# Second L3 attention step (A1): rescheduling the forward/backward tile work on the scalar and tensor engines around the coarse threshold search

A Trainium2 kernel in raw Bass, reviewed for correctness before it was run.

## The reference

~~~python
import numpy as np
import jax
import jax.numpy as jnp
def _softmax(x, axis=-1):
    return jax.nn.softmax(x, axis=axis)
def _gelu(x):
    return jax.nn.gelu(x, approximate=True)
def _silu(x):
    return jax.nn.silu(x)
def _sigmoid(x):
    return jax.nn.sigmoid(x)
def _layernorm(x, axis=-1, eps=1e-05):
    m = jnp.mean(x, axis=axis, keepdims=True)
    v = jnp.var(x, axis=axis, keepdims=True)
    return (x - m) / jnp.sqrt(v + eps)
def _scatter_add(tgt, idx, src, axis=0):
    return tgt.at[idx].add(src)
def _segment_sum(src, seg, n):
    return jax.ops.segment_sum(src, seg, n)
kernel_name = 'mk_adj_preln_d4_adj_r2_af1c97'
def setup_inputs(seed: int=0):
    np.random.seed(seed)
    _w = jnp.asarray
    def _rec_inputs():
        import jax
        import jax.numpy as jnp
        _gk = jax.random.key(seed)
        x = 7.22e-05 + 1 * jax.random.normal(jax.random.fold_in(_gk, 1), (1354, 256), jnp.float32)
        _w = (1.0 + jnp.arange(1354, dtype=jnp.float32)) ** (-0.5)
        _w = _w / _w.mean()
        _pij = jnp.clip(0.00295421 * _w[:, None] * _w[None, :], 0.0, 1.0)
        _a = jax.random.uniform(jax.random.fold_in(_gk, 2), (1354, 1354)) < _pij
        _a = jnp.logical_or(_a, jnp.eye(1354, dtype=bool))
        _af = _a.astype(jnp.float32)
        _af = _af * jax.random.uniform(jax.random.fold_in(_gk, 3), (1354, 1354), jnp.float32, 0.05, 1)
        adj = _af
        return (x, adj)
    x, adj = _rec_inputs()
    def _L0_gnn_setup():
        import jax, jax.numpy as jnp
        import numpy as np
        N = 8192
        IN_F = 256
        OUT_F = 256
        key = jax.random.key(seed)
        k1, k2, k3, k4, k5 = jax.random.split(key, 5)
        stdv = 1.0 / np.sqrt(OUT_F)
        inp = {'input': jax.random.normal(k1, (N, IN_F), dtype=jnp.float32), 'adj': jax.random.uniform(k2, (N, N), dtype=jnp.float32), 'weight': jax.random.uniform(k3, (IN_F, OUT_F), dtype=jnp.float32, minval=-stdv, maxval=stdv), 'learnable_diag_1': 0.01 * jax.random.normal(k4, (IN_F,), dtype=jnp.float32), 'bias': jax.random.uniform(k5, (OUT_F,), dtype=jnp.float32, minval=-stdv, maxval=stdv)}
        return inp
    _L0_gnn_all = _L0_gnn_setup()
    _L0_gnn_in = {k: v for k, v in _L0_gnn_all.items() if k in ('weight', 'learnable_diag_1', 'bias')}
    del _L0_gnn_all
    def _L1_gnn_setup():
        import jax, jax.numpy as jnp
        import numpy as np
        N = 3072
        D_IN = 256
        D_OUT = 256
        DENSITY = 0.005
        key = jax.random.key(seed)
        ks = jax.random.split(key, 12)
        x = jax.random.normal(ks[0], (N, D_IN), dtype=jnp.float32)
        adj_a = (jax.random.uniform(ks[1], (N, N)) < DENSITY).astype(jnp.float32)
        adj_b = (jax.random.uniform(ks[2], (N, N)) < DENSITY).astype(jnp.float32)
        W_sa = jax.random.normal(ks[3], (D_IN, D_OUT), dtype=jnp.float32) * (1.414 / np.sqrt(D_IN + D_OUT))
        a_sa = jax.random.normal(ks[4], (1, 2 * D_OUT), dtype=jnp.float32) * (1.414 / np.sqrt(1 + 2 * D_OUT))
        stdv = 1.0 / np.sqrt(D_OUT)
        W_gcnb = jax.random.uniform(ks[5], (D_IN, D_OUT), minval=-stdv, maxval=stdv, dtype=jnp.float32)
        b_gcnb = jax.random.uniform(ks[6], (D_OUT,), minval=-stdv, maxval=stdv, dtype=jnp.float32)
        s = 1.0 / np.sqrt(2 * D_IN)
        Wa = jax.random.uniform(ks[7], (1, 2 * D_IN), minval=-s, maxval=s, dtype=jnp.float32)
        ba = jax.random.uniform(ks[8], (1,), minval=-s, maxval=s, dtype=jnp.float32)
        Wb = jax.random.uniform(ks[9], (1, 2 * D_IN), minval=-s, maxval=s, dtype=jnp.float32)
        bb = jax.random.uniform(ks[10], (1,), minval=-s, maxval=s, dtype=jnp.float32)
        return {'x': x, 'adj_a': adj_a, 'adj_b': adj_b, 'W_sa': W_sa, 'a_sa': a_sa, 'W_gcnb': W_gcnb, 'b_gcnb': b_gcnb, 'Wa': Wa, 'ba': ba, 'Wb': Wb, 'bb': bb}
    _L1_gnn_all = _L1_gnn_setup()
    _L1_gnn_in = {k: v for k, v in _L1_gnn_all.items() if k in ('W_sa', 'a_sa', 'W_gcnb', 'b_gcnb', 'Wa', 'ba', 'Wb', 'bb')}
    del _L1_gnn_all
    def _L2_gnn_setup():
        import jax, jax.numpy as jnp
        import numpy as np
        N = 4096
        D = 256
        L = 2
        NEG_SLOPE = 0.01
        def _gat_layer(x, W, adj):
            proj = x @ W
            Wh, Ws = jnp.split(proj, 2, axis=-1)
            scores = Wh @ Ws.T
            a = jax.nn.softmax(scores, axis=-1) * adj
            out = a @ Wh
            out = out + x
            return jax.nn.leaky_relu(out, NEG_SLOPE)
        key = jax.random.key(seed)
        k1, k2, k3 = jax.random.split(key, 3)
        inputs = jax.random.normal(k1, (N, D), dtype=jnp.float32)
        adj = jax.random.randint(k2, (N, N), 0, 2).astype(jnp.float32)
        W_stack = jax.random.normal(k3, (L, D, 2 * D), dtype=jnp.float32) * (1.0 / np.sqrt(D))
        return {'inputs': inputs, 'adj': adj, 'W_stack': W_stack}
    _L2_gnn_all = _L2_gnn_setup()
    _L2_gnn_in = {k: v for k, v in _L2_gnn_all.items() if k in ('W_stack',)}
    del _L2_gnn_all
    def _L3_gnn_setup():
        import jax, jax.numpy as jnp
        import numpy as np
        N, D_IN, D_ATTN, STEPS, P_NUC, TAU = (2048, 256, 64, 2, 0.9, 1.0)
        LN_EPS = 1e-05
        def _xavier(key, shape):
            fan_in, fan_out = (shape[-2], shape[-1])
            lim = np.sqrt(6.0 / (fan_in + fan_out))
            return jax.random.uniform(key, shape, jnp.float32, -lim, lim)
        def _adj_from_feats(Xa, W1, W2, W3):
            Q = Xa @ W1
            K = Xa @ W3
            logits = Q @ W2 @ K.T / TAU
            idx = jnp.argsort(-logits, axis=1)
            vals = jnp.take_along_axis(logits, idx, axis=1)
            csum = jnp.cumsum(jax.nn.softmax(vals, axis=1), axis=1)
            k_i = jnp.sum(csum < P_NUC, axis=1) + 1
            ranks = jnp.arange(logits.shape[1])[None, :]
            keep_sorted = ranks < k_i[:, None]
            inv = jnp.argsort(idx, axis=1)
            keep = jnp.take_along_axis(keep_sorted, inv, axis=1)
            masked = jnp.where(keep, logits, -jnp.inf)
            return jax.nn.softmax(masked, axis=1)
        key = jax.random.key(seed)
        ks = jax.random.split(key, 9)
        return {'X': jax.random.normal(ks[0], (N, D_IN), jnp.float32), 'S': jax.random.uniform(ks[1], (N, N), jnp.float32), 'W1': _xavier(ks[2], (D_IN, D_ATTN)), 'W2': _xavier(ks[3], (D_ATTN, D_ATTN)), 'W3': _xavier(ks[4], (D_IN, D_ATTN)), 'U1': _xavier(ks[5], (STEPS, D_IN, D_IN)), 'U2': _xavier(ks[6], (STEPS, D_IN, D_IN)), 'U3': _xavier(ks[7], (STEPS, D_IN, D_IN)), 'gamma': jnp.ones((D_IN,), jnp.float32), 'beta': jnp.zeros((D_IN,), jnp.float32)}
    _L3_gnn_all = _L3_gnn_setup()
    _L3_gnn_in = {k: v for k, v in _L3_gnn_all.items() if k in ('W1', 'W2', 'W3', 'U1', 'U2', 'U3', 'gamma', 'beta')}
    del _L3_gnn_all
    return {'x': x, 'adj': adj, 'L0_gnn_weight': _L0_gnn_in['weight'], 'L0_gnn_learnable_diag_1': _L0_gnn_in['learnable_diag_1'], 'L0_gnn_bias': _L0_gnn_in['bias'], 'L1_gnn_W_sa': _L1_gnn_in['W_sa'], 'L1_gnn_a_sa': _L1_gnn_in['a_sa'], 'L1_gnn_W_gcnb': _L1_gnn_in['W_gcnb'], 'L1_gnn_b_gcnb': _L1_gnn_in['b_gcnb'], 'L1_gnn_Wa': _L1_gnn_in['Wa'], 'L1_gnn_ba': _L1_gnn_in['ba'], 'L1_gnn_Wb': _L1_gnn_in['Wb'], 'L1_gnn_bb': _L1_gnn_in['bb'], 'L2_gnn_W_stack': _L2_gnn_in['W_stack'], 'L3_gnn_W1': _L3_gnn_in['W1'], 'L3_gnn_W2': _L3_gnn_in['W2'], 'L3_gnn_W3': _L3_gnn_in['W3'], 'L3_gnn_U1': _L3_gnn_in['U1'], 'L3_gnn_U2': _L3_gnn_in['U2'], 'L3_gnn_U3': _L3_gnn_in['U3'], 'L3_gnn_gamma': _L3_gnn_in['gamma'], 'L3_gnn_beta': _L3_gnn_in['beta']}
def reference(x, adj, L0_gnn_weight, L0_gnn_learnable_diag_1, L0_gnn_bias, L1_gnn_W_sa, L1_gnn_a_sa, L1_gnn_W_gcnb, L1_gnn_b_gcnb, L1_gnn_Wa, L1_gnn_ba, L1_gnn_Wb, L1_gnn_bb, L2_gnn_W_stack, L3_gnn_W1, L3_gnn_W2, L3_gnn_W3, L3_gnn_U1, L3_gnn_U2, L3_gnn_U3, L3_gnn_gamma, L3_gnn_beta):
    import jax
    import jax.numpy as jnp
    def _L0_gnn_ref(input, adj, weight, learnable_diag_1, bias):
        import jax, jax.numpy as jnp
        import numpy as np
        N = 8192
        IN_F = 256
        OUT_F = 256
        e1 = jnp.matmul(adj, input)
        e2 = e1 * (learnable_diag_1 + 1.0)
        return jnp.matmul(input - e2, weight) + bias
    def _L1_gnn_ref(x, adj_a, adj_b, W_sa, a_sa, W_gcnb, b_gcnb, Wa, ba, Wb, bb):
        import jax, jax.numpy as jnp
        import numpy as np
        N = 3072
        D_IN = 256
        D_OUT = 256
        DENSITY = 0.005
        type_sum_a = adj_a @ x
        type_sum_b = adj_b @ x
        attn_a = jax.nn.sigmoid(jnp.concatenate([type_sum_a, x], axis=1) @ Wa.T + ba)
        attn_b = jax.nn.sigmoid(jnp.concatenate([type_sum_b, x], axis=1) @ Wb.T + bb)
        h = x @ W_sa
        Hd = h.shape[1]
        s_left = h @ a_sa[0, :Hd]
        s_right = h @ a_sa[0, Hd:]
        scores = s_left[:, None] + s_right[None, :]
        e = jnp.where(adj_a != 0, jnp.exp(-jax.nn.leaky_relu(scores, 0.01)), 0.0)
        attn = e / (jnp.sum(e, axis=1, keepdims=True) + 1e-05)
        x_a = attn @ h
        x_b = adj_b @ (x @ W_gcnb) + b_gcnb
        return jax.nn.sigmoid(attn_a * x_a + attn_b * x_b)
    def _L2_gnn_ref(inputs, adj, W_stack):
        import jax, jax.numpy as jnp
        import numpy as np
        N = 4096
        D = 256
        L = 2
        NEG_SLOPE = 0.01
        def _gat_layer(x, W, adj):
            proj = x @ W
            Wh, Ws = jnp.split(proj, 2, axis=-1)
            scores = Wh @ Ws.T
            a = jax.nn.softmax(scores, axis=-1) * adj
            out = a @ Wh
            out = out + x
            return jax.nn.leaky_relu(out, NEG_SLOPE)
        x = inputs
        for l in range(W_stack.shape[0]):
            x = _gat_layer(x, W_stack[l], adj)
        return x
    def _L3_gnn_ref(X, S, W1, W2, W3, U1, U2, U3, gamma, beta):
        import jax, jax.numpy as jnp
        import numpy as np
        N, D_IN, D_ATTN, STEPS, P_NUC, TAU = (2048, 256, 64, 2, 0.9, 1.0)
        LN_EPS = 1e-05
        def _xavier(key, shape):
            fan_in, fan_out = (shape[-2], shape[-1])
            lim = np.sqrt(6.0 / (fan_in + fan_out))
            return jax.random.uniform(key, shape, jnp.float32, -lim, lim)
        def _adj_from_feats(Xa, W1, W2, W3):
            Q = Xa @ W1
            K = Xa @ W3
            logits = Q @ W2 @ K.T / TAU
            idx = jnp.argsort(-logits, axis=1)
            vals = jnp.take_along_axis(logits, idx, axis=1)
            csum = jnp.cumsum(jax.nn.softmax(vals, axis=1), axis=1)
            k_i = jnp.sum(csum < P_NUC, axis=1) + 1
            ranks = jnp.arange(logits.shape[1])[None, :]
            keep_sorted = ranks < k_i[:, None]
            inv = jnp.argsort(idx, axis=1)
            keep = jnp.take_along_axis(keep_sorted, inv, axis=1)
            masked = jnp.where(keep, logits, -jnp.inf)
            return jax.nn.softmax(masked, axis=1)
        n = X.shape[0]
        S = S + jnp.eye(n, dtype=X.dtype)
        Rf = S / jnp.clip(S.sum(axis=1, keepdims=True), 1e-12)
        Rb = S / jnp.clip(S.sum(axis=0), 1e-12)[:, None]
        Xf, Xb, Xa = (X, X, X)
        Z = jnp.zeros_like(X)
        for s in range(STEPS):
            A = _adj_from_feats(Xa, W1, W2, W3)
            Xf = Rf @ Xf
            Xb = Rb @ Xb
            Xa = A @ Xa
            Z = Z + (Xf @ U1[s] + Xb @ U2[s] + Xa @ U3[s])
        Y = X + Z
        mu = Y.mean(axis=-1, keepdims=True)
        var = Y.var(axis=-1, keepdims=True)
        return (Y - mu) / jnp.sqrt(var + LN_EPS) * gamma + beta
    h = jnp.maximum(_layernorm(x, axis=-1), 0.0)
    x = x + _L0_gnn_ref(h, adj, L0_gnn_weight, L0_gnn_learnable_diag_1, L0_gnn_bias)
    h = jnp.maximum(_layernorm(x, axis=-1), 0.0)
    x = x + _L1_gnn_ref(h, adj, adj, L1_gnn_W_sa, L1_gnn_a_sa, L1_gnn_W_gcnb, L1_gnn_b_gcnb, L1_gnn_Wa, L1_gnn_ba, L1_gnn_Wb, L1_gnn_bb)
    h = jnp.maximum(_layernorm(x, axis=-1), 0.0)
    x = x + _L2_gnn_ref(h, adj, L2_gnn_W_stack)
    h = jnp.maximum(_layernorm(x, axis=-1), 0.0)
    x = x + _L3_gnn_ref(h, adj, L3_gnn_W1, L3_gnn_W2, L3_gnn_W3, L3_gnn_U1, L3_gnn_U2, L3_gnn_U3, L3_gnn_gamma, L3_gnn_beta)
    return x
_drawn_inputs = setup_inputs
def setup_inputs(seed=0):
    import zlib
    import numpy as np
    out = dict(_drawn_inputs(seed))
    spreads = {'L3_gnn_gamma': (1.0, 0.2), 'L3_gnn_beta': (0.0, 0.1)}
    factors = {'L0_gnn_learnable_diag_1': 5.644,
     'L1_gnn_a_sa': 4.005,
     'L1_gnn_b_gcnb': 7.942,
     'L1_gnn_Wa': 3.981,
     'L2_gnn_W_stack': 4.307}
    for name, (base, spread) in spreads.items():
        noise = np.random.default_rng([zlib.crc32(name.encode()), seed]).standard_normal(out[name].shape)
        drawn = base * np.exp(spread * noise) if base else spread * noise
        out[name] = jnp.asarray(drawn.astype(out[name].dtype))
    for name, factor in factors.items():
        out[name] = (out[name] * factor).astype(out[name].dtype)
    return out
~~~

## The kernel before

This version passed the check below.

Parts that the change does not touch are left out, as marked.

~~~python
from contextlib import ExitStack
import concourse.bass as bass
from concourse import mybir
F32 = mybir.dt.float32
F32R = mybir.dt.float32r
U32 = mybir.dt.uint32
ALU = mybir.AluOpType
ACT = mybir.ActivationFunctionType
AX = mybir.AxisListType
P = 128
N = 1354
NT = -(-N // P)
NP = NT * P
D = 256
KB = D // P
BANK = 512
CHUNKS = [(c, min(BANK, N - c)) for c in range(0, N, BANK)]
LN_EPS = 1e-5
SLOPE = 0.01
P_NUC = 0.9
RT = 4
PIECES = [(0, 4), (4, 8), (8, NT)]
BASE_BITS = 0x38000000
TOP_BIT = 26
SEARCH_BITS = 27
COARSE_BITS = {"A0": 5, "A1": 8}
ACT_TILES = 4
T_BANKS = 5
LIFT = 2.0 ** 60
T_FIRST = 2
DVE_TILES = NT - ACT_TILES
PJ = {name: NT * k for k, name in enumerate(["L0", "L1", "L2a", "L2b", "L3q", "L3a"])}
GA = {name: NT * k for k, name in enumerate(["L0", "L1b", "L1a", "L2a", "L2b", "A0", "A1"])}
STR = {name: NT * k for k, name in enumerate(["L2a", "L2b", "A0", "A1"])}
GAL1A = [GA["L1b"] + 2 * t + 2 for t in range(NT)]
GAL1B = [GA["L1b"] + 2 * t + 1 for t in range(NT)]
SCO = {name: NT * k for k, name in enumerate(["L2a", "L2b", "A0", "A1"])}
MSK = {name: NT * k for k, name in enumerate(["L1a", "L2a", "L2b"])}
KEEP = {name: NT * k for k, name in enumerate(["A0", "A1"])}
WPREP = {name: k + 1 for k, name in enumerate(["L0", "L1", "L1r", "L2a", "L2b", "L3q", "L3a"])}
NORM = {name: k + 1 for k, name in enumerate(["L0", "L1", "L2", "L3", "end"])}
def wait(eng, sem, value):
    if isinstance(value, int) and value <= 0:
        return
    eng.wait_ge(sem, value)
def pipeline(eng, *steps, peel=3, first=0, ring=2):
    def turn(t, place, static):
        for lag, step in steps:
            if static and not 0 <= t - lag < NT:
                continue
            step(t - lag, (place - lag) % ring)
    for t in range(first, peel):
        turn(t, t % ring, True)
    if peel < NT:
        assert (NT - peel) % ring == 0
        with eng.Fori(peel, NT - ring + 1, ring) as t:
            for k in range(ring):
                turn(t + k, (peel + k) % ring, False)
    for t in range(NT, NT + max(lag for lag, _ in steps)):
        turn(t, t % ring, True)
def later(step, first):
    def rest(t, place):
        if not isinstance(t, int) or t >= first:
            step(t, place)
    return rest
def each_tile(eng, step):
    with eng.Fori(0, NT, 1) as t:
        step(t)
def build(nc, x, adjT, w0, d0, b0, w_sa, a_sa, w_gc, b_gc, wa, ba, wb, bb, w_l2, w1, w2, w3, u1, u2, u3, gamma,
          beta, out):
    with ExitStack() as ctx:
        def sb(name, shape, dt=F32, at=ctx):
            return at.enter_context(nc.sbuf_tensor(name, shape, dt))
        def sem(name):
            return ctx.enter_context(nc.semaphore(name))
        X = sb("x_rows", [P, NT, D])
        H = sb("h_rows", [P, NT, D])
        Y = sb("y_rows", [P, NT, D])
        with ExitStack() as whole:
            F1 = sb("feat1", [P, NT, D + 3], F32, whole)
            F2 = sb("feat2", [P, NT, D + 1], F32, whole)
        with ExitStack() as whole:
            FG = sb("feat_fb", [P, NT, 2 * D], F32, whole)
        FH = sb("feat_hi", [P, NT, D + 2], F32R)
        FL = sb("feat_lo", [P, NT, D + 2], F32R)
        sb("feat_rest", [P, 16])
        with ExitStack() as whole:
            L1S = sb("e_strip", [P, 2, NP], F32, whole)
            ADJ = sb("adj_strip", [P, 2, NT, P], F32, whole)
        SH = sb("strip_hi_buf", [P, 2, NT, P], F32R)
        SL = sb("strip_lo_buf", [P, 2, NT, P], F32R)
        TMP = sb("tmp", [P, NP])
        with ExitStack() as whole:
            UW = sb("u_weights", [P, KB, 4 * D], F32, whole)
        WH = sb("w_hi_buf", [P, KB, 520], F32R)
        WL = sb("w_lo_buf", [P, KB, 520], F32R)
# ... lines 97 to 130 left out
        with ExitStack() as scope:
            AT = sb("adj_t", [P, NT, NP], F32, scope)
            with ExitStack() as s1:
                SLB = sb("s_left", [P, NP], F32, s1)
# ... lines 135 to 141 left out
            with ExitStack() as s2:
                TH = sb("whs_t_hi", [P, 4, NP], F32R, s2)
                TL = sb("whs_t_lo", [P, 4, NP], F32R, s2)
                QH = sb("q_hi", [P, 2, KB, P], F32R, s2)
                QL = sb("q_lo", [P, 2, KB, P], F32R, s2)
                vrow = sb("vrow", [P, D], F32, s2)
        with ExitStack() as scope:
            E = sb("e_rows", [P, NT, N], F32, scope)
            with ExitStack() as s4:
                TQH = sb("qk_t_hi", [P, 2, NP], F32R, s4)
                TQL = sb("qk_t_lo", [P, 2, NP], F32R, s4)
            with ExitStack() as s5:
                EQ = sb("is_tie", [P, NT, N], mybir.dt.uint8, s5)
                UR = sb("u_rows_fb", [P, 2, 2 * D], F32, s5)
            sb("qk_hold", [P, 4 * NP], F32, scope)
            AQ = sb("aq_hi_lo", [P, 2, P], F32R, scope)
            sb("aq_hold", [P, 2, P], F32, scope)
            VQH = sb("wqk_hi", [P, KB, D], F32R, scope)
            VQL = sb("wqk_lo", [P, KB, D], F32R, scope)
            with ExitStack() as s6:
                UT = sb("u_turned_fb", [P, 2, 4 * KB, P], F32, s6)
            UA = sb("u_rows_a", [P, NT, D], F32, scope)
# ... lines 164 to 168 left out
        SC = ctx.enter_context(nc.psum_tensor("scores", [P, 3 * BANK], F32))
        TP = ctx.enter_context(nc.psum_tensor("turned_ps", [P, 3 * BANK], F32))
        OUT = [ctx.enter_context(nc.psum_tensor(f"out{b}", [P, BANK], F32)) for b in range(2)]
        pbank = [[SC[:, 0:BANK], SC[:, BANK:2 * BANK], SC[:, 2 * BANK:]],
                 [OUT[0][:, :], OUT[1][:, :], TP[:, 2 * BANK:]]]
        TPS = TP[:, 0:NP].rearrange("p (j i) -> p j i", j=NT)
# ... lines 175 to 197 left out
        s_gathered, s_scaled, y_from_h = sem("s_gathered"), sem("s_scaled"), sem("y_from_h")
        t_gathered, t_scaled, t_turned, t_copied, t_product, t_done, flag_read = (sem(n) for n in (
            "t_gathered", "t_scaled", "t_turned", "t_copied", "t_product", "t_done", "flag_read"))
        cand_ready, act_step = sem("cand_ready"), sem("act_step")
        flag_ready, flag_sum = sem("flag_ready"), sem("flag_sum")
# ... lines 203 to 219 left out
        def turned_width(t, r):
            if r % 2:
                return t * P - P, 2 * P
            if isinstance(t, int) and t == NT - 1:
                return t * P, P
            return None, 0
        def turned_products(t, r, banks):
            c, n = turned_width(t, r)
            return [(c, n, pbank[r // 2][1 + k][:, 0:2 * n].rearrange("p (k i) -> p k i", k=2),
                     slice(2 * k, 2 * k + 2)) for k in range(banks if n else 0)]
        def s_half(t):
            bank = pbank[0][t // 2] if t < 6 else TP[:, (t // 2 - 3) * BANK:(t // 2 - 2) * BANK]
            return bank[:, (t % 2) * D:(t % 2 + 1) * D]
        def t_bank(t):
            k = t % T_BANKS
            return [SC, TP][k // 3][:, (k % 3) * BANK:(k % 3 + 1) * BANK]
        t_z, flag_out = TP[:, 2 * BANK:2 * BANK + D], TP[0:1, 2 * BANK + D:2 * BANK + D + 3]
# ... lines 237 to 239 left out
        def _(sp):
# ... lines 241 to 285 left out
            sp.wait_ge(projected, PJ["L3q"] + NT)
            adj_strips(lambda t: [(s_gathered, t - 1)] if t >= 2 else [], range(NT), lambda t: t)
            adj_strips(lambda t: [(s_gathered, NT - 1 + t)], range(T_FIRST), lambda t: NT + t)
            sp.wait_ge(strip_turned, SCO["A0"] + NT)
            sp.dma_start(raw[:, :, 0:D], w_rows(u3[0])).then_inc(ld_w, 16)
            sp.dma_start(raw[:, :, D:2 * D], w_rows(u3[1])).then_inc(ld_w, 16)
            sp.wait_ge(projected, PJ["L3a"] + NT)
            u_weights()
            adj_strips(lambda t: [(t_gathered, t - 1)] if t >= T_FIRST + 2 else [], range(T_FIRST, NT), lambda t: NT + t)
            for k, (t0, t1) in enumerate(PIECES):
                sp.wait_ge(fin, k + 1)
# ... lines 297 to 301 left out
        LD = {}
# ... lines 303 to 307 left out
        def _(pool):
# ... lines 309 to 332 left out
            for name in ("L2a", "L2b"):
                pool.wait_ge(proj_read, PJ[name] + NT)
                pool.wait_ge(proj_hi, PJ[name] + NT)
                pipeline(pool, (0, q_l2(SCO[name])))
            for name, pj in (("A0", "L3q"), ("A1", "L3a")):
                pool.wait_ge(proj_read, PJ[pj] + NT)
                pool.wait_ge(proj_hi, PJ[pj] + NT)
# ... lines 340 to 349 left out
        def _(act):
# ... lines 351 to 374 left out
            def evac(p0, *parts):
                def step(t, r):
                    wait(act, projected, p0 + t + 1)
                    ins = None
                    for part in parts:
                        done = part(t, r)
                        ins = ins if done is None else done
                    ins.then_inc(proj_hi, 1)
                return step
            def project_rows(p0, stage, *parts, peel=7, before=()):
                pipeline(act, (2, turn(p0)), (0, stage), *before, (4, evac(p0, *parts)), peel=peel, ring=RT)
            def turned_part(dst, banks):
                def part(t, r):
                    for c, n, src, which in turned_products(t, r, banks):
                        ins = act.activation(dst(c, n)[:, which, :], src, ACT.Copy)
                    return ins if turned_products(t, r, banks) else None
                return part
            def copy_part(dst, bank, c0, n, scale=None):
                def part(t, r):
                    b = r % 2
                    if scale is None:
                        return act.activation(dst(t), pbank[b][bank][:, c0:c0 + n], ACT.Copy)
                    return act.activation(dst(t), pbank[b][bank][:, c0:c0 + n], ACT.Copy,
# ... lines 398 to 455 left out
                act.activation(U1B[:, t0:t1, :], U1B[:, t0:t1, :], ACT.Sigmoid).then_inc(sig_out, 1)
            root("L2")
            act.wait_ge(x_l1, 1)
            def norm_h(t, r=0):
                act.activation(H[:, bass.ds(t, 1), :], X[:, bass.ds(t, 1), :], ACT.Relu, bias=nmr[:, bass.ds(t, 1)],
                               scale=rstd[:, bass.ds(t, 1)]).then_inc(h_rows, 1)
            for name in ("L2a", "L2b"):
                if name == "L2b":
                    split_w("L2b", WH[:, :, 0:2 * D], raw[:, :, 0:2 * D])
                    act.wait_ge(gather_read, GA["L2a"] + NT)
                act.wait_ge(w_lo, WPREP[name])
                act.wait_ge(gathered, GA[name])
                project_rows(
                    PJ[name], stage_norm(PJ[name]) if name == "L2a" else stage_copy(PJ[name], H), copy_part(lambda t: FH[:, bass.ds(t, 1), 0:D], 0, 0, D),
                    turned_part(lambda c, n: TH[:, :, bass.ds(c, n)], 2),
                    before=[(1, norm_h)] if name == "L2a" else [])
                act.wait_ge(pads, 1)
                act.wait_ge(projected, PJ[name] + NT)
                pipeline(act, (0, exp_l2(SCO[name])), (1, hi_of_tmp(name, [TMP, TMP])))
            act.wait_ge(gathered, GA["L2b"] + NT)
            act.wait_ge(gather_read, GA["L2b"] + NT)
            split_w("L3q", VQH[:, :, :], raw[:, :, 0:D])
            root("L3")
            act.wait_ge(w_lo, WPREP["L3q"])
            project_rows(
                PJ["L3q"], stage_norm(PJ["L3q"]), lambda t, r: act.activation(relu_sum[:, bass.ds(t, 1)], var[:, bass.ds(t, 1)], ACT.Copy),
                turned_part(lambda c, n: TQH[:, :, bass.ds(c, n)], 1), before=[(1, norm_h)])
            def exp_a(s0):
                def step(t, b):
                    wait(act, maxed, s0 + t + 1)
                    act.activation(E[:, bass.ds(t, 1), :], [SC, TP][b][:, 0:N], ACT.Exp, bias=nmax[:, bass.ds(t, 1)],
                                   accum_out=zsum[:, bass.ds(t, 1)]).then_inc(exped, 1)
                return step
            def coarse(name):
                out2 = UA[:, :, :].rearrange("p t d -> p (t d)")
                before = COARSE_BITS["A0"] if name == "A1" else 0
                with act.Fori(0, COARSE_BITS[name], 1) as i:
                    act.wait_ge(cand_ready, i + (before + 1))
                    for k in range(2 * ACT_TILES):
                        t = DVE_TILES + k // 2
                        if k >= 2:
                            act.wait_ge(act_step, i * (2 * ACT_TILES) + (before * 2 * ACT_TILES + k - 1))
                        act.activation(out2[:, (k % 2) * N:(k % 2 + 1) * N], E[:, t, :],
                                       [ACT.Relu, ACT.Sign][k % 2], bias=nudged[:, t:t + 1],
                                       accum_out=[relu_sum, sign_sum][k % 2][:, t:t + 1]).then_inc(act_step, 1)
            def strip_of_turned(name):
                def step(t, b):
                    wait(act, strip_turned, SCO[name] + t + 1)
                    wait(act, gathered, GA[name] + t - 1)
                    act.activation(ADJ[:, b, :, :], turned_a[b], ACT.Copy).then_inc(strip_hi, 1)
                return step
            def diff_row(name):
                def step(t, b):
                    wait(act, kept, KEEP[name] + t)
                    wait(act, row_diff, KEEP[name] + t)
                    act.activation(tie_row[1], E[:, bass.ds(t, 1), :], ACT.Identity, bias=lifted[:, bass.ds(t, 1)],
                                   scale=LIFT).then_inc(row_diff, 1)
                return step
            def scale_s(t):
                act.wait_ge(s_gathered, min(t + 2 - t % 2, NT))
                act.activation(FG[:, t, 0:D], s_half(t), ACT.Copy, scale=rrow[:, t:t + 1])
                act.activation(FG[:, t, D:2 * D], s_half(t), ACT.Copy, scale=rcol[:, t:t + 1]).then_inc(s_scaled, 1)
            def scale_t(t):
                act.wait_ge(t_gathered, t + 1)
                if t >= 2:
                    act.wait_ge(t_turned, t - 1)
                act.activation(UR[:, t % 2, 0:D], t_bank(t)[:, 0:D], ACT.Copy, scale=rrow[:, t:t + 1])
                act.activation(UR[:, t % 2, D:2 * D], t_bank(t)[:, D:2 * D], ACT.Copy,
                               scale=rcol[:, t:t + 1]).then_inc(t_scaled, 1)
            def copy_t(t):
                act.wait_ge(t_turned, t + 1)
                if t >= 2:
                    act.wait_ge(t_product, t - 1)
                for b in range(2):
                    ins = act.activation(UT[:, t % 2, 2 * KB * b:2 * KB * (b + 1), :],
                                         OUT[b][:, :].rearrange("p (k i) -> p k i", k=2 * KB), ACT.Copy)
                ins.then_inc(t_copied, 1)
            def out_t(t):
                act.wait_ge(t_product, t + 1)
                act.activation(Y[:, t, :], t_z, ACT.Copy).then_inc(t_done, 1)
            def finish_t(t0, t1):
                scale_t(t0)
                for t in range(t0, t1):
                    if t + 1 < t1:
                        scale_t(t + 1)
                    copy_t(t)
                    out_t(t)
            pipeline(act, (0, exp_a(SCO["A0"])))
            coarse("A0")
            for t in range(NT):
                scale_s(t)
            finish_t(0, T_FIRST)
            act.wait_ge(projected, PJ["L3q"] + NT)
            act.wait_ge(limit_ready, 1)
            pipeline(act, (0, diff_row("A0")), (1, strip_of_turned("A0")))
            split_w("L3a", WH[:, :, 0:2 * D], raw[:, :, 0:2 * D])
            act.wait_ge(gather_read, GA["A0"] + NT)
            act.wait_ge(w_lo, WPREP["L3a"])
            project_rows(
                PJ["L3a"], stage_copy(PJ["L3a"], UA), copy_part(lambda t: H[:, bass.ds(t, 1), :], 0, D, D),
                turned_part(lambda c, n: TQH[:, :, bass.ds(c, n)], 1))
            pipeline(act, (0, exp_a(SCO["A1"])))
            coarse("A1")
            finish_t(T_FIRST, NT)
            act.wait_ge(projected, PJ["L3a"] + NT)
            act.wait_ge(limit_ready, 2)
            pipeline(act, (0, diff_row("A1")), (1, strip_of_turned("A1")))
            act.wait_ge(var_ready, NORM["end"])
            act.activation(std[:, :], var[:, :], ACT.Sqrt).then_inc(std_ready, 1)
            act.wait_ge(norm_ready, NORM["end"])
            def last(t):
                act.activation(Y[:, bass.ds(t, 1), :], Y[:, bass.ds(t, 1), :], ACT.Identity,
                               bias=nmr[:, bass.ds(t, 1)], scale=rstd[:, bass.ds(t, 1)]).then_inc(fin_a, 1)
            each_tile(act, last)
        @block.tensor
        def _(pe):
            def turn(p0):
                def step(t, r):
                    b = r % 2
                    wait(pe, staged, p0 + t + 1)
                    wait(pe, turn_hi, p0 + t - 1)
                    wait(pe, turn_lo, p0 + t - 1)
                    for k in range(KB):
                        ins = pe.transpose(TP[:, BANK * b + k * P:BANK * b + (k + 1) * P],
                                           rows_in[:, r, k * P:(k + 1) * P], ident[:, :])
                    ins.then_inc(turned, 1)
                return step
            def rows_times(r, dst, wh, wl, c0, n):
                terms = [(hT_H, wh), (hT_L, wh), (hT_H, wl)]
                for m, (left, right) in enumerate(terms):
                    for k in range(KB):
                        ins = pe.matmul(dst, left[:, k, r, :], right[:, k, c0:c0 + n], start=(m == 0 and k == 0),
                                        stop=(m == 2 and k == KB - 1))
                return ins
            def rows_times_turned(r0, r1, dst, wh, wl, c0):
                terms = [(wh, hT_H), (wh, hT_L), (wl, hT_H)]
                for m, (left, right) in enumerate(terms):
# ... lines 593 to 596 left out
            def turned_blocks(t, r, wh, wl, blocks):
                ins = None
                for k in range(blocks):
                    _, n = turned_width(t, r)
# ... lines 601 to 613 left out
            def blocks_read(p0, t, r):
                back = 3 if r % 2 else 2
                wait(pe, proj_read, p0 + t - back)
                wait(pe, proj_hi, p0 + t - back)
# ... lines 618 to 748 left out
            def gather_s(t):
# ... lines 750 to 752 left out
                pe.matmul(s_half(t), ident[:, :], H[:, t, :], start=False, stop=True).then_inc(s_gathered, 1)
            def gather_t(t):
                pe.wait_ge(ld_strip[(NT + t) % 2], 16 * ((NT + t) // 2 + 1))
                if t >= T_BANKS:
                    pe.wait_ge(t_scaled, t - T_BANKS + 1)
                for j in range(NT):
                    pe.matmul(t_bank(t), ADJ[:, (NT + t) % 2, j, :], FG[:, j, :], start=(j == 0), stop=False)
# ... lines 760 to 768 left out
            def project_t(t):
                pe.wait_ge(t_copied, t + 1)
                if t >= 1:
                    pe.wait_ge(t_done, t)
                for c in range(4):
                    for k in range(KB):
                        pe.matmul(t_z, UT[:, t % 2, KB * c + k, :], UW[:, k, c * D:(c + 1) * D],
                                  start=(c == 0 and k == 0), stop=False)
                pe.matmul(t_z, ident[:, :], Y[:, t, :], start=False, stop=True).then_inc(t_product, 1)
            def raised(name, k):
                pe.wait_ge(flag_ready, 2 * (name == "A1") + k + 1)
                pe.matmul(flag_out[:, k:k + 1], onezero[:, 0, 0:1], flags[:, k:k + 1], start=True,
                          stop=True).then_inc(flag_sum, 1)
                pe.wait_ge(flag_read, 2 * (name == "A1") + k + 1)
            def proj_l3a(t, r):
                blocks_read(PJ["L3a"], t, r)
                turned_blocks(t, r, VQH, VQL, 2)
                rows_read(PJ["L3a"], t)
                return rows_times(r, pbank[r % 2][0], WH, WL, 0, 2 * D)
            def proj_l3q(t, r):
                blocks_read(PJ["L3q"], t, r)
                both = turned_blocks(t, r, VQH, VQL, 2)
                return both if both is not None else pe.transpose(pbank[0][0][:, 0:P], ident[:, :], ident[:, :])
            project_rows(PJ["L3q"], proj_l3q)
            for name, pj in (("A0", "L3q"), ("A1", "L3a")):
                pe.wait_ge(proj_read, PJ[pj] + NT)
                pe.wait_ge(proj_hi, PJ[pj] + NT)
                pipeline(pe, (0, scores_a(SCO[name])))
                pe.wait_ge(exped, SCO[name] + NT)
                if name == "A0":
                    pe.wait_ge(h_rows, 2 * NT)
                    for t in range(NT):
                        gather_s(t)
                    pe.wait_ge(s_scaled, NT)
                    for t in range(T_FIRST):
                        gather_t(t)
                    pe.wait_ge(ld_u, 16 * 4)
                    pe.wait_ge(y_from_h, 1)
                    for t in range(T_FIRST):
                        turn_t(t)
                    for t in range(T_FIRST):
                        project_t(t)
                    pe.wait_ge(t_done, T_FIRST)
                    raised(name, 0)
                    raised(name, 1)
                else:
                    pe.wait_ge(ld_u, 16 * 8)
                    for t in range(T_FIRST, T_FIRST + T_BANKS):
                        gather_t(t)
                    turn_t(T_FIRST)
                    for t in range(T_FIRST, NT):
                        if t + T_BANKS < NT:
                            gather_t(t + T_BANKS)
                        if t + 1 < NT:
                            turn_t(t + 1)
                        project_t(t)
                        if t == T_FIRST + 1:
                            pe.wait_ge(t_done, t + 1)
                            raised(name, 0)
                        if t == NT - 3:
                            pe.wait_ge(t_done, t + 1)
                            raised(name, 1)
                    pe.wait_ge(t_done, NT)
                pipeline(pe, (0, turn_a(name)), (1, gather_whole(name)))
                if name == "A0":
                    pe.wait_ge(w_lo, WPREP["L3a"])
                    pe.wait_ge(gather_read, GA["A0"] + NT)
                    project_rows(PJ["L3a"], proj_l3a)
        @block.vector
        def _(dve):
            seq = [0]
            def then(ins):
                seq[0] += 1
                ins.then_inc(dve_seq, 1)
                dve.wait_ge(dve_seq, seq[0])
            base = {}
            def chain(s, per_tile):
                b0_ = base.get(id(s), 0)
                base[id(s)] = b0_ + NT * per_tile
                def link(t, k, ins):
                    ins.then_inc(s, 1)
                    dve.wait_ge(s, t * per_tile + (b0_ + k))
                return link
            def stat(t, src):
                return dve.bn_stats(stats[:, bass.ds(t, 1), :], src[:, bass.ds(t, 1), :])
            def norm_stats(name):
                for t in range(NT):
                    ins = dve.bn_aggr(mv[:, t, :], stats[:, t, :])
                then(ins)
                dve.tensor_scalar(var[:, :], mv[:, :, 1], LN_EPS, None, ALU.add).then_inc(var_ready, 1)
                dve.wait_ge(std_ready, NORM[name])
                then(dve.reciprocal(rstd[:, :], std[:, :]))
                dve.scalar_tensor_tensor(out=nmr[:, :], in0=mv[:, :, 0], scalar=-1.0, in1=rstd[:, :], op0=ALU.mult,
                                         op1=ALU.mult).then_inc(norm_ready, 1)
            def split_w(name, dst, src, hi):
                dve.wait_ge(w_hi, WPREP[name])
                dve.tensor_tensor(dst, src, hi.bitcast(F32), ALU.subtract).then_inc(w_lo, 1)
# ... lines 866 to 886 left out
            def lo_of_turned(t, r, dst_lo, dst_hi, banks):
                ins = None
                for c, n, src, which in turned_products(t, r, banks):
                    ins = lo(dst_lo[:, which, bass.ds(c, n)], src, dst_hi[:, which, bass.ds(c, n)])
# ... lines 891 to 905 left out
            dve.wait_ge(ld_small, 16 * 2)
            then(dve.tensor_scalar(d1[:, :], d1[:, :], 1.0, None, ALU.add))
            dve.wait_ge(ld_w, LD["L0"])
            for k in range(KB):
                ins = dve.tensor_scalar(raw[:, k, D:2 * D], raw[:, k, 0:D], d1[:, k:k + 1], None, ALU.mult)
            ins.then_inc(raw_ready, 1)
            split_w("L0", WL[:, :, 0:2 * D], raw[:, :, 0:2 * D], WH[:, :, 0:2 * D])
# ... lines 913 to 955 left out
            for c in range(2):
                ins = dve.tensor_scalar(vab[:, :, c:c + 1], vab[:, :, c:c + 1], bab[:, c:c + 1], None, ALU.add)
            then(ins)
            def lrelu_l1(t):
# ... lines 960 to 974 left out
            def read_l1a(t):
                dve.wait_ge(gate_out, t + 1)
                dve.tensor_scalar(tab[:, t, :], tab[:, t, :], 1.0, None, ALU.add).then_inc(dve_tail, 1)
                dve.wait_ge(gathered, GAL1A[t])
                link_t(t, 2, dve.tensor_scalar(den[:, t:t + 1], OUT[1][:, D:D + 1], 1e-5, None, ALU.add))
                dve.tensor_tensor(den[:, t:t + 1], den[:, t:t + 1], tab[:, t, 0:1], ALU.mult).then_inc(dve_tail, 1)
                link_t(t, 4, dve.reciprocal(tab[:, t, 1:2], tab[:, t, 1:2]))
                dve.reciprocal(ra[:, t:t + 1], den[:, t:t + 1])
                link_t(t, 5, dve.tensor_scalar(U1B[:, t, :], U1B[:, t, :], tab[:, t, 1:2], None, ALU.mult))
                dve.scalar_tensor_tensor(out=U1B[:, t, :], in0=OUT[1][:, 0:D], scalar=ra[:, t:t + 1],
                                         in1=U1B[:, t, :], op0=ALU.mult, op1=ALU.add).then_inc(gather_read, 1)
# ... lines 986 to 1015 left out
            for name in ("L2a", "L2b"):
                last = name == "L2b"
                if last:
                    dve.wait_ge(gather_read, GA["L2a"] + NT)
                    dve.wait_ge(ld_w, LD["L2b"])
                    mark(raw_ready)
                    split_w("L2b", WL[:, :, 0:2 * D], raw[:, :, 0:2 * D], WH[:, :, 0:2 * D])
                def evac_l2(t, r):
                    ins = lo(row(FL, t), pbank[r % 2][0][:, 0:D], row(FH, t))
                    both = lo_of_turned(t, r, TL, TH, 2)
                    return ins if both is None else both
                project_rows(PJ[name], evac_l2)
                def top(t, b):
# ... lines 1029 to 1035 left out
                def lo_masked(t, b):
                    wait(dve, strip_hi, STR[name] + t + 1)
                    wait(dve, gathered, GA[name] + t - 1)
                    lo(SL[:, b, :, :], strip, SH[:, b, :, :]).then_inc(strip_lo, 1)
                link2 = chain(dve_tail, 4 if last else 2)
                def read_l2(t, b):
                    wait(dve, exped, SCO[name] + t + 1)
# ... lines 1043 to 1045 left out
                    ins = dve.scalar_tensor_tensor(out=row(H, t), in0=vrow[:, :], scalar=SLOPE, in1=vrow[:, :],
                                                   op0=ALU.mult, op1=ALU.max)
                    if last:
                        link2(t, 3, ins)
                        link2(t, 4, dve.tensor_tensor(row(X, t), row(X, t), row(H, t), ALU.add))
# ... lines 1051 to 1060 left out
            def evac_l3q(t, r):
                both = lo_of_turned(t, r, TQL, TQH, 1)
                return dve.memset(one(mass, t), 0.0) if both is None else both
            project_rows(PJ["L3q"], evac_l3q)
            dve.wait_ge(consts, 7)
            for name in ("A0", "A1"):
                def top_a(t, b):
                    wait(dve, scored, SCO[name] + t + 1)
                    dve.tensor_reduce(one(nmax, t), [SC, TP][b][:, 0:N], AX.X, ALU.max, negate=True).then_inc(maxed, 1)
                pipeline(dve, (0, top_a))
                dve.wait_ge(exped, SCO[name] + NT)
                n = int(name == "A1")
                dve.tensor_scalar(target, zsum, P_NUC, None, ALU.mult)
                for kt in kept_t:
                    ins = dve.memset(kt[:, N:NP], 0.0)
                then(ins)
                def search(s, turns, base, own):
                    dve.memset(cut.bitcast(U32), BASE_BITS).then_inc(s, 1)
                    dve.memset(bits.bitcast(U32), 1 << TOP_BIT).then_inc(s, 1)
                    dve.wait_ge(s, base + 2)
                    steps = own + (7 if own < NT else 5)
                    def search_turn(i):
                        done = [0]
# ... lines 1084 to 1091 left out
                        if own < NT:
                            dve.tensor_scalar(nudged, cand, -(1.0 - 2.0 ** -20), None,
                                              ALU.mult).then_inc(cand_ready, 1)
                        first = done[0]
                        for t in range(own):
                            if t >= 2:
                                reached(first + t - 1)
                            last = counted(dve.scalar_tensor_tensor(
                                out=kept_t[t % 2][:, 0:N], in0=E[:, t, :], scalar=cand[:, t:t + 1], in1=E[:, t, :],
                                op0=ALU.is_ge, op1=ALU.mult, accum_out=mass[:, t:t + 1]))
                        counted(dve.tensor_single_scalar(bits.bitcast(U32), bits.bitcast(U32), 1,
                                                         ALU.logical_shift_right))
                        if own < NT:
                            dve.wait_ge(act_step, i * (2 * ACT_TILES) + ((n * COARSE_BITS["A0"] + 1) * 2 * ACT_TILES))
                            reached(counted(dve.scalar_tensor_tensor(
                                out=acc[:, own:], in0=sign_sum[:, own:], scalar=float(N), in1=nudged[:, own:],
                                op0=ALU.add, op1=ALU.mult)))
                            last = counted(dve.scalar_tensor_tensor(
                                out=mass[:, own:], in0=acc[:, own:], scalar=-0.5, in1=relu_sum[:, own:],
                                op0=ALU.mult, op1=ALU.add))
                        reached(last)
                        reached(counted(dve.tensor_tensor(keep, mass, target, ALU.is_ge)))
                        reached(counted(dve.tensor_tensor(cand, cand, keep, ALU.mult)))
                        reached(counted(dve.tensor_tensor(cut, cut, cand, ALU.max)))
                        assert done[0] == steps
                    with dve.Fori(0, turns - turns % 2, 2) as i:
                        search_turn(i)
                        search_turn(i + 1)
                    if turns % 2:
                        search_turn(turns - 1)
                    return 2 + steps * turns
                seq[0] += search(dve_seq, COARSE_BITS[name], seq[0], DVE_TILES)
                then(dve.tensor_single_scalar(upper.bitcast(U32), cut.bitcast(U32),
                                              (1 << (TOP_BIT + 1 - COARSE_BITS[name])) - 1, ALU.bitwise_or))
                then(dve.tensor_scalar(upper, upper, 1.0 + 2.0 ** -23, None, ALU.mult))
                y8, m8 = (top8[:, k, :, :] for k in range(2))
                in9, sum9 = (run9[:, k, :, :] for k in range(2))
# ... lines 1129 to 1190 left out
                def settle_ties():
# ... lines 1192 to 1219 left out
                    any_bad = raised_flag(1, bad, step)
                    with dve.If(any_bad >= 1):
                        g = general[name]
                        b1 = search(g, SEARCH_BITS, 0, NT)
# ... lines 1224 to 1229 left out
                        for t in range(NT):
                            dve.tensor_scalar(EQ[:, t, :], E[:, t, :], cut[:, t:t + 1], None,
                                              ALU.is_equal).then_inc(g, 1)
                        dve.tensor_copy(upper, cut).then_inc(g, 1)
# ... lines 1234 to 1260 left out
                def read_a(t, b):
                    wait(dve, kept, KEEP[name] + t + 1)
                    link_a(t, 1, dve.reciprocal(one(rkept, t), one(zkept, t)))
                    if name == "A0":
                        return dve.tensor_scalar(row(UA, t), OUT[b][:, 0:D], one(rkept, t), None, ALU.mult)
                    dve.wait_ge(t_done, NT)
                    link_y(t, 1, dve.scalar_tensor_tensor(out=row(Y, t), in0=OUT[b][:, 0:D], scalar=one(rkept, t),
                                                          in1=row(Y, t), op0=ALU.mult, op1=ALU.add))
# ... lines 1269 to 1274 left out
                def set_limit():
                    dve.tensor_scalar(lifted, upper, -LIFT, None, ALU.mult).then_inc(limit_ready, 1)
                with dve.If(unsettled < 1):
                    set_limit()
                    mark(flag_ready)
                    mark(flag_read)
                    dve.wait_ge(t_done, T_FIRST)
                    pipeline(dve, (0, keep_e), (2, read(GA[name], read_a)), peel=NT)
                with dve.If(unsettled >= 1):
                    settle_ties()
                    set_limit()
                    dve.wait_ge(t_done, T_FIRST)
                    pipeline(dve, (0, keep_untied), (2, read(GA[name], read_a)), peel=NT)
                dve.wait_ge(gather_read, GA[name] + NT)
# ... lines 1289 to 1307 left out
_ORDER = ["x", "adjT", "L0_gnn_weight", "L0_gnn_learnable_diag_1", "L0_gnn_bias", "L1_gnn_W_sa", "L1_gnn_a_sa",
          "L1_gnn_W_gcnb", "L1_gnn_b_gcnb", "L1_gnn_Wa", "L1_gnn_ba", "L1_gnn_Wb", "L1_gnn_bb", "L2_gnn_W_stack",
          "L3_gnn_W1", "L3_gnn_W2", "L3_gnn_W3", "L3_gnn_U1", "L3_gnn_U2", "L3_gnn_U3", "L3_gnn_gamma", "L3_gnn_beta"]
def kernel(**inputs):
# ... lines 1312 to 1323 left out
    for name in _ORDER:
        a = _np.ascontiguousarray(inputs[name])
        arrays[f"in_{name}"] = a
        args.append(nc.dram_tensor(f"in_{name}", a.shape, _mybir.dt.from_np(a.dtype), kind="ExternalInput").ap())
    args.append(nc.dram_tensor("out_rows", (N, D), _mybir.dt.float32, kind="ExternalOutput").ap())
# ... lines 1329 to 1332 left out
~~~

## The change

The change fills idle time in step A1 of the last layer. The scalar engine pauses its coarse search after `T_AMID` = 6 of 8 turns, scales tiles 2 and 3 of the forward/backward product, and then finishes the search, so the tensor engine can turn and gather further tiles meanwhile. After that the scalar engine keeps scaling two tiles ahead of `copy_t`. The tensor engine gathers seven tiles ahead, and its two flag reductions move later, the second to after the tile loop.

~~~diff
--- before.py
+++ after.py
@@ -27,8 +27,9 @@
 ACT_TILES = 4
 T_BANKS = 5
 LIFT = 2.0 ** 60
 T_FIRST = 2
+T_AMID = 6
 DVE_TILES = NT - ACT_TILES
 PJ = {name: NT * k for k, name in enumerate(["L0", "L1", "L2a", "L2b", "L3q", "L3a"])}
 GA = {name: NT * k for k, name in enumerate(["L0", "L1b", "L1a", "L2a", "L2b", "A0", "A1"])}
 STR = {name: NT * k for k, name in enumerate(["L2a", "L2b", "A0", "A1"])}
@@ -485,12 +486,13 @@
                     wait(act, maxed, s0 + t + 1)
                     act.activation(E[:, bass.ds(t, 1), :], [SC, TP][b][:, 0:N], ACT.Exp, bias=nmax[:, bass.ds(t, 1)],
                                    accum_out=zsum[:, bass.ds(t, 1)]).then_inc(exped, 1)
                 return step
-            def coarse(name):
+            def coarse(name, first=0, last=None):
+                last = COARSE_BITS[name] if last is None else last
                 out2 = UA[:, :, :].rearrange("p t d -> p (t d)")
                 before = COARSE_BITS["A0"] if name == "A1" else 0
-                with act.Fori(0, COARSE_BITS[name], 1) as i:
+                with act.Fori(first, last, 1) as i:
                     act.wait_ge(cand_ready, i + (before + 1))
                     for k in range(2 * ACT_TILES):
                         t = DVE_TILES + k // 2
                         if k >= 2:
@@ -554,10 +556,17 @@
             project_rows(
                 PJ["L3a"], stage_copy(PJ["L3a"], UA), copy_part(lambda t: H[:, bass.ds(t, 1), :], 0, D, D),
                 turned_part(lambda c, n: TQH[:, :, bass.ds(c, n)], 1))
             pipeline(act, (0, exp_a(SCO["A1"])))
-            coarse("A1")
-            finish_t(T_FIRST, NT)
+            coarse("A1", 0, T_AMID)
+            scale_t(T_FIRST)
+            scale_t(T_FIRST + 1)
+            coarse("A1", T_AMID)
+            for t in range(T_FIRST, NT):
+                copy_t(t)
+                if t + 2 < NT:
+                    scale_t(t + 2)
+                out_t(t)
             act.wait_ge(projected, PJ["L3a"] + NT)
             act.wait_ge(limit_ready, 2)
             pipeline(act, (0, diff_row("A1")), (1, strip_of_turned("A1")))
             act.wait_ge(var_ready, NORM["end"])
@@ -815,21 +824,21 @@
                     pe.wait_ge(ld_u, 16 * 8)
                     for t in range(T_FIRST, T_FIRST + T_BANKS):
                         gather_t(t)
                     turn_t(T_FIRST)
+                    for t in range(T_FIRST + T_BANKS, T_FIRST + T_BANKS + 2):
+                        gather_t(t)
                     for t in range(T_FIRST, NT):
-                        if t + T_BANKS < NT:
-                            gather_t(t + T_BANKS)
                         if t + 1 < NT:
                             turn_t(t + 1)
                         project_t(t)
-                        if t == T_FIRST + 1:
+                        if t + T_BANKS + 2 < NT:
+                            gather_t(t + T_BANKS + 2)
+                        if t == T_FIRST + 3:
                             pe.wait_ge(t_done, t + 1)
                             raised(name, 0)
-                        if t == NT - 3:
-                            pe.wait_ge(t_done, t + 1)
-                            raised(name, 1)
                     pe.wait_ge(t_done, NT)
+                    raised(name, 1)
                 pipeline(pe, (0, turn_a(name)), (1, gather_whole(name)))
                 if name == "A0":
                     pe.wait_ge(w_lo, WPREP["L3a"])
                     pe.wait_ge(gather_read, GA["A0"] + NT)
~~~

## The check

The check is the build for the chip, then a run in the instruction-level simulator with its race detector on. The run must end, and the outputs must be finite and agree with the reference within bounds. The ways it can end:

A. it passes
B. a data race: two accesses to the same memory (SBUF, PSUM or DRAM) that nothing orders, a PSUM bank conflict among them
C. a semaphore race: a wait that different increments can meet, or an increment or clear that is not ordered with a wait and can change what the wait sees
D. deadlock or hang: instructions wait on each other for ever, whether the build finds the cycle, the simulator stops, or the run times out
E. NaN or inf turns up in an output or on the way
F. wrong values: finite, but they differ from the reference by more than the check allows
G. a read of memory that was never written or still holds another tile's data, or an access out of bounds
H. the build refuses the kernel: no space, an operand or instruction that the hardware rules do not allow, or a check of the builder such as low-precision accumulation
I. the chip stops the program with an error

## The review, before the run

Sizes: NT = 11, T_FIRST = 2, T_BANKS = 5, D = 256, N = 1354. `COARSE_BITS["A1"]` = 8, so the search runs as turns 0..5 and then 6..7.

**Search counts: safe.** `i` keeps its absolute value, so `cand_ready >= i + 6` and `act_step >= i*8 + 40 + k - 1` are unchanged. The vector engine's `act_step` wait still matches eight increments per turn.

**Deadlock: none found.**
- Tiles 0 and 1 were finished in A0, so `scale_t(2)` and `scale_t(3)` need `t_turned` >= 1 and >= 2, which already hold. They also need only gathers 2 and 3.
- `gather_t(7)` and `gather_t(8)` need `t_scaled` >= 3 and >= 4, both reached before the second search part.
- `gather_t(9)` after `project_t(2)` needs `scale_t(4)`, which the scalar engine issues before `out_t(2)`. `gather_t(10)` and `scale_t(5)` pair the same way.
- `raised(name, 0)` at t = 5 waits for `t_done` >= 6. The vector engine needs nothing from later tiles to get there.
- `raised(name, 1)` after `t_done >= NT` is met by `mark(flag_ready)` or by `settle_ties`.

**PSUM: safe.**
- A bank is gathered again only after `t_scaled >= t - 4`, the scale that drained it.
- `t_z` and `flag_out` share TP bank 2. Each flag matmul follows a `t_done` wait, and `flag_read` holds the next product back.

**UR: safe.** `scale_t(t+2)` waits for `t_turned >= t+1`, so the transpose of the same half has read it. UR lies over part of TQL, but `t_gathered` >= 3 comes after all A1 score matmuls.

**UT against the search scratch: the least trusted place.** `s6` closes before `UA = sb("u_rows_a", ...)`, so UT and UA start at the same address. `coarse` uses UA as `out2`. Activation k = 6 of each turn writes elements 0..1353 and k = 7 writes 1354..2707. `copy_t(2)` writes UT[:, 0], which is elements 0..1023. That is a write over the last turn's k = 6 output.

Both writers are the scalar engine, but this code does not rely on program order for such pairs. `coarse` alternates two scratch halves that nobody reads, and still waits on its own `act_step` before reusing one. The vector search does the same for `kept_t[t % 2]` with `reached(first + t - 1)`. Those waits serve only write-after-write.

Before the change, `copy_t(2)` waited for `t_turned >= 3`. The turn of tile 2 needed `scale_t(2)`, which followed the whole search on the scalar engine. The chain search → `t_scaled` → `t_turned` → `copy_t(2)` therefore ordered the two writes.

Now `scale_t(2)` is issued after turn 5. `t_turned` = 3 can be reached while turns 6 and 7 are still to run.
- In turn 7 the last self-wait, at k = 7, asks for `act_step` >= 7*8 + 40 + 6 = 102. That covers k = 0..5 of the turn, not k = 6 (count 103) or k = 7 (count 104).
- The other wait of `copy_t(2)`, `t_product >= 1`, was met in A0.
- The scalar engine does not wait on the vector engine between the search and `copy_t(2)`.

So no semaphore orders turn 7's k = 6 write before `copy_t(2)`'s write to the same bytes. `copy_t(3)` is ordered again, through `t_copied`, `turn_t(3)` and `t_turned` >= 4. An `act_step >= 104` wait before the loop would close the gap.

**Numerics: unchanged.** The products and their order per tile are the same. If the engine retires in order, the values come out right, so only the race detector would object.

The remaining doubt is whether the detector judges two writes of one engine by semaphores alone. The self-waits on never-read scratch say that program order alone is not enough for such a pair.

Chances: A 23%, B 68%, C 2%, D 3%, E 1%, F 1%, G 1%, H 1%, I 0%.

Forecast: B.

## The result

The version failed with a data race.

~~~text
RaceCondition: Single-core race (core 0)
WRITE(u_turned_fb) without proper synchronization with prior op WRITE(u_rows_a) which is Activation instruction #653, but this WRITE is only synchronized with Activation instructions through #652.
Prior Instruction I-1651 : ACT Activation wait:S[act_step]>=R[Activation_tmp_1648] out=[dt.float32@u_rows_a_set:[[2816, 128], [1, 1354]], dt.float32@small_set+219:[[374, 128], [1, 1]]] in=[dt.float32@e_rows_set+13540:[[14894, 128], [1, 1354]], dt.float32@small_set+208:[[374, 128], [1, 1]], 1, 0] func=ActivationFunctionType.Relu  update:S[act_step]++1
Current Instruction I-1660 : ACT Activation wait:S[t_product]>=1 out=[dt.float32@u_turned_fb_set:[[2048, 128], [1, 512]]] in=[dt.float32@out0_set:[[512, 128], [1, 512]], 0, 1, 0] func=ActivationFunctionType.Copy 
~~~

## The repair

A later version passed the same check. Against the failing version:

~~~diff
--- before.py
+++ after.py
@@ -555,18 +555,19 @@
             act.wait_ge(w_lo, WPREP["L3a"])
             project_rows(
                 PJ["L3a"], stage_copy(PJ["L3a"], UA), copy_part(lambda t: H[:, bass.ds(t, 1), :], 0, D, D),
                 turned_part(lambda c, n: TQH[:, :, bass.ds(c, n)], 1))
             pipeline(act, (0, exp_a(SCO["A1"])))
             coarse("A1", 0, T_AMID)
             scale_t(T_FIRST)
             scale_t(T_FIRST + 1)
             coarse("A1", T_AMID)
+            act.wait_ge(act_step, sum(COARSE_BITS.values()) * 2 * ACT_TILES)
             for t in range(T_FIRST, NT):
                 copy_t(t)
                 if t + 2 < NT:
                     scale_t(t + 2)
                 out_t(t)
             act.wait_ge(projected, PJ["L3a"] + NT)
             act.wait_ge(limit_ready, 2)
             pipeline(act, (0, diff_row("A1")), (1, strip_of_turned("A1")))
             act.wait_ge(var_ready, NORM["end"])
~~~

## Why

**What collided.** The earlier write, I-1651, is a `Relu` activation into `u_rows_a_set` at offset 0, 1354 elements long. Its input starts at `e_rows_set+13540`, and 13540 / 1354 = 10, so it reads tile 10. In `coarse`, `t = DVE_TILES + k // 2` with DVE_TILES = 7. Tile 10 with `Relu` (even k) is therefore k = 6. That step writes the first half of `out2`, a flat view of UA.

The later write, I-1660, copies 512 elements from `out0_set` to offset 0 of `u_turned_fb_set` and waits for `t_product` >= 1. In `copy_t` the wait is `t_product >= t - 1`, so this is t = 2, b = 0, writing `UT[:, 0, 0:4, :]`.

UT is allocated inside `with ExitStack() as s6:`. That stack closes before `UA = sb("u_rows_a", ...)`, so both buffers start at the same address.

**What ordered them.** Inside `coarse`, step k >= 2 of turn i waits for `act_step` >= i*8 + 40 + k - 1. In the last turn, i = 7, the last such wait is at k = 7: 56 + 40 + 6 = 102. It covers that turn's steps k = 0..5. Step k = 6 is increment 103 and k = 7 is 104.

This agrees with the message. With consecutive numbering, k = 5 is #652 and k = 6 is #653, and the copy "is only synchronized with Activation instructions through #652". An earlier turn's k = 6 is already covered by the last turn's waits, so the step at fault is that of turn 7.

Nothing after the search added order.
- The wait `t_product >= 1` was met in A0, where `project_t` ran for tiles 0 and 1.
- The wait `t_turned >= 3` needs the turn of tile 2, which needs `scale_t(2)`. The change issues `scale_t(T_FIRST)` before `coarse("A1", T_AMID)`, so that chain proves nothing about turns 6 and 7.
- The `cand_ready` value for turn 7 follows the vector engine's `act_step` waits up to turn 6 (96), not the one for turn 7.

**Why the version before passed.** There `coarse("A1")` ran whole, and `finish_t(T_FIRST, NT)` issued `scale_t(2)` after it. Waiting for the turn of tile 2 then meant waiting, by way of the tensor engine, for a scalar-engine instruction behind the whole search. That detour ordered UT after the UA scratch, though no scalar-engine line after the search waited for the last scratch writes as such. Splitting the search moved the start of the detour in front of the last scratch writes.

**The repair.** It is one line: `act.wait_ge(act_step, sum(COARSE_BITS.values()) * 2 * ACT_TILES)`. The value is 13 * 2 * 4 = 104, the total of both searches. It sits after the second `coarse` call and before the first `copy_t`. It waits for completion of both last scratch writes, k = 6 and k = 7, before the first write to UT in A1.

This is a real order on the writer's own semaphore, so it cures the race and does not merely hide it. It cannot hang by itself, because the scalar engine has already issued all 104 increments ahead of the wait. The split search, the two-tile lead of `scale_t`, and the moved gathers and flags stay as they were, and that version passed. With the wait in place they needed no change for this check.

**Not settled.** The run stopped at this pair and shows no output values. Whether `copy_t(3)`, which overlaps both scratch halves, would also have been reported is not shown. The body of `turn_t` is left out, and the repair's wait covers that pair anyway.

## On a chip

Nothing shown says that the values would go wrong on a chip. The Trainium skill's page "PSUM — Partial Sum Buffer" calls the ScalarE queue strict FIFO, "ScalarE: Activation LUTs" measures an overlap of only about 93 ns between back-to-back ACTIVATEs, and in the code a whole 1354-element activation (k = 7) lies between the two writes. If the older write did land late it would spoil the turned data of tile 2, but that is inference and not run.

## The review in hindsight

The forecast was B, and the review named the exact pair: the last turn's k = 6 scratch write against `copy_t(2)`.

Two steps decided it. It noticed that `s6` closes before UA is allocated, so UT and UA share bytes. It then counted the last self-wait: "`act_step` >= 7*8 + 40 + 6 = 102. That covers k = 0..5 of the turn, not k = 6". The tool reported that same boundary as #652 against #653. It also traced why the earlier version was ordered, through `scale_t(2)` standing behind the whole search.

Its open doubt was whether the checker judges two writes of one engine by semaphores. It answered this from the code's own waits on scratch that nobody reads, and the run agreed. The wait it proposed, `act_step >= 104`, is the one the repair adds.

One side remark, that `copy_t(3)` "is ordered again" through `turn_t(3)`, cannot be read off directly, since the body of `turn_t` is not printed. It fits the code that is: `copy_t` reads the same two `OUT` banks for every tile, so the next turn has to wait for the copy before it. The run does not test it, and the forecast did not depend on it.

## What to carry to other kernels

When an instruction is moved earlier, list what its completion used to prove to others, including its own engine by way of a second one. Such a detour may have been the only order between two buffers that share an address. Count the last self-wait of a loop against its last increments: a wait that trails by two leaves the final writes uncovered on exit. Scratch that nobody reads still needs that order before its bytes are given to another buffer, even when one engine other than the tensor engine does both writes.
